# A change to a kernel

A Trainium2 kernel in raw Bass. Each change is traced through the code before it is run; then its result is given, and at the end why.

## The inputs

The reference program's inputs, by name, type and shape:

~~~text
x: float32 [8, 512, 512]
ctx_768: float32 [8, 512, 384]
L0_xattn_Wv: float32 [256, 512]
L0_xattn_bv: float32 [256]
L0_xattn_Wt: float32 [256, 384]
L0_xattn_bt: float32 [256]
L0_ffn_w1: float32 [2048, 512]
L0_ffn_conv_w: float32 [2048, 1, 3]
L0_ffn_conv_b: float32 [2048]
L0_ffn_w2: float32 [512, 2048]
L1_xattn_w_q: float32 [512, 512]
L1_xattn_b_q: float32 [512]
L1_xattn_w_k: float32 [384, 512]
L1_xattn_b_k: float32 [512]
L1_xattn_w_v: float32 [384, 512]
L1_xattn_b_v: float32 [512]
L1_xattn_w_o: float32 [512, 512]
L1_xattn_b_o: float32 [512]
L1_ffn_W_r: float32 [512, 512]
L1_ffn_W_k: float32 [512, 512]
L1_ffn_W_v: float32 [512, 512]
L1_ffn_mu_r: float32 [512]
L1_ffn_mu_k: float32 [512]
~~~

## The kernel

This version passes the check below. Parts that the changes do not touch are left out, as marked.

~~~python
from contextlib import ExitStack
import numpy as np
import concourse.bass as bass
from concourse import mybir
F32 = mybir.dt.float32
F16 = mybir.dt.float16
BF16 = mybir.dt.bfloat16
ALU = mybir.AluOpType
ACT = mybir.ActivationFunctionType
AX = mybir.AxisListType
P = 128
B, S, D = 8, 512, 512
DC, H0, F = 384, 256, 2048
NH, DH = 16, 32
TT = S // P
KD, KC, KH, KF = D // P, DC // P, H0 // P, F // P
NG = 4
# ... lines 18 to 20 left out
WS = 64.0
MROW = 3 * DH
MS = 64.0
class Tally:
    def __init__(self, sem, per, by=1):
        self.sem, self.per, self.by = sem, per, by
    def count(self, b, k):
        return b * (self.per * self.by) + k * self.by + 1
    def wait(self, eng, b, k):
        n = self.count(b, k)
        if isinstance(n, int) and n <= 1:
            return
        eng.wait_ge(self.sem, n)
        if not isinstance(n, int) and eng.engine in (mybir.EngineType.Pool, mybir.EngineType.DVE, mybir.EngineType.SP):
            eng.nop(nofuse=True)
# ... lines 36 to 48 left out
def program(nc, x_d, ctx_d, wv_d, bv_d, wt_d, bt_d, w1_d, cw_d, cb_d, w2_d,
            wq_d, bq_d, wk_d, bk_d, wvv_d, bvv_d, wo_d, bo_d, wr_d, wkk_d, wvo_d, mur_d, muk_d, out_d):
    with ExitStack() as ctx:
        X = ctx.enter_context(nc.sbuf_tensor("X", [P, B * TT * D], F32))
        ident = ctx.enter_context(nc.sbuf_tensor("ident", [P, P], F32))
        ones = ctx.enter_context(nc.sbuf_tensor("ones", [P, P], F32))
        mhalf = ctx.enter_context(nc.sbuf_tensor("mhalf", [P, TT], F32))
        pairs = [ctx.enter_context(nc.psum_tensor(f"bank{i}", [P, 2, 512], F32)) for i in range(4)]
# ... lines 57 to 61 left out
        env = dict(nc=nc, X=X, ident=ident, ones=ones, mhalf=mhalf, banks=banks, pairs=pairs, tile=tile, sems=sems)
        sm = lambda n, shape, dt=F32: ctx.enter_context(nc.sbuf_tensor("sm_" + n, shape, dt))
        env.update(zz=sm("zz", [P, 2 * KD * (S + 1)], F16), cx=sm("cx", [P, 4 * KD * S], F16),
                   wq=sm("wq", [P, 2 * KD * D], F16), wkv=sm("wkv", [P, 4 * KC * D], F16),
                   mu=sm("mu", [P, 2 * KD]), omu=sm("omu", [P, 2 * KD]))
        rows_of = lambda x, lo, hi: x[:, lo * S:hi * S].rearrange("p (c s) -> p c s", s=S)
        zz, cx = env["zz"], env["cx"]
        env.update(rows_of=rows_of, zh=rows_of(zz, 0, KD), zl=rows_of(zz, KD, 2 * KD),
                   cf=cx[:, 0:2 * KC * S].bitcast(F32).rearrange("p (c s) -> p c s", s=S),
                   ch=rows_of(cx, 2 * KC, 3 * KC), cl=rows_of(cx, 3 * KC, 4 * KC),
                   z=env["wkv"][:, 0:2 * TT * D].bitcast(F32).rearrange("p (q d) -> p q d", d=D))
        with ExitStack() as ffn:
            raw = [ffn.enter_context(nc.sbuf_tensor(n, [P, k], F32))
# ... lines 75 to 88 left out
        softmax_attention(env, ctx_d, bq_d, bk_d, wvv_d, bvv_d, wo_d, bo_d, wr_d, wkk_d, mur_d, muk_d)
# ... lines 90 to 94 left out
def norm_tools(env, a, sem, tally, load=None, parts=False):
# ... lines 96 to 107 left out
    def normalise(e, b, tiles=range(TT)):
# ... lines 109 to 111 left out
        for q in tiles:
            e.tensor_scalar(z[:, q, :], tile(b, q), mv[:, q, 0:1], rstd[:, q:q + 1],
                            ALU.subtract, ALU.mult).then_inc(s_z.sem, 1)
# ... lines 115 to 137 left out
def load_split(items, s_raw, s_hi, s_lo):
    def sync(e, which=range(len(items))):
        for n in which:
            src, stage, hi, lo = items[n]
            e.dma_start(stage.rearrange("p (c n) -> p c n", n=src.shape[2]), src).then_inc(s_raw[n], 16)
    def scalar(e, which=range(len(items))):
        for n in which:
            src, stage, hi, lo = items[n]
            e.wait_ge(s_raw[n], 16)
            e.activation(hi, stage, ACT.Copy, scale=WS).then_inc(s_hi, 1)
    def vector(e, which=range(len(items))):
        for n in which:
            src, stage, hi, lo = items[n]
            e.wait_ge(s_hi, n + 1)
            e.scalar_tensor_tensor(lo, stage, WS, hi, ALU.mult, ALU.subtract).then_inc(s_lo, 1)
# ... lines 153 to 156 left out
def cosine_attention(env, x_d, ctx_d, wv_d, bv_d, wt_d, bt_d, raw, w1_d, w2_d, cw_d, cb_d):
    nc, X, tile, banks, ident, ones = (env[k] for k in ("nc", "X", "tile", "banks", "ident", "ones"))
    with ExitStack() as ctx:
        sb = lambda n, shape, dt=F32: ctx.enter_context(nc.sbuf_tensor("a_" + n, shape, dt))
        sem = lambda n: env["sems"]["a"][n]
# ... lines 162 to 185 left out
        s_hi, s_lo, s_bias, s_const, s_ws = (sem(n) for n in ("hi", "lo", "bias", "const", "ws"))
        s_raw, LOADED = [sem(f"raw{i}") for i in range(2)], 32
# ... lines 188 to 199 left out
        ws, wa, wvec = load_split([
            (wt_d.rearrange("(c p) n -> p c n", p=P), stage[:, KD * H0:(KD + KC) * H0], wth[:, :], wtl[:, :]),
            (wv_d.rearrange("(c p) n -> p c n", p=P), stage[:, 0:KD * H0], wvh[:, :], wvl[:, :])],
            s_raw, s_hi, s_lo)
# ... lines 204 to 228 left out
        def _(e):
            e.memset(ident[:, :], 0.0).then_inc(s_const, 1)
            e.memset(ones[:, :], 1.0).then_inc(s_const, 1)
# ... lines 232 to 237 left out
            def context(b):
                s_ch.wait(e, b, 1)
                e.tensor_tensor(cl[:, :, :], cf[:, :, :], ch[:, :, :], ALU.subtract).then_inc(s_cl.sem, 1)
            def split(b, i):
# ... lines 242 to 245 left out
                e.tensor_tensor(pl[:, m, :], pf[:, m, :], ph[:, m, :], ALU.subtract).then_inc(s_pl.sem, 1)
# ... lines 247 to 250 left out
            def centre(b):
                s_rstd.wait(e, b, 1)
                e.tensor_tensor(nmr[:, :], mv[:, :, 0], rstd[:, :], ALU.mult).then_inc(s_nmr.sem, 1)
                s_nmr.wait(e, b, 1)
                e.tensor_scalar(nmr[:, :], nmr[:, :], -1.0, None, ALU.mult).then_inc(s_nmr.sem, 1)
# ... lines 256 to 273 left out
        def _(e):
            def high(b, c):
                s_proj.wait(e, b, 0)
                s_T.wait(e, b, c + 1)
                e.activation(zh[:, c, :], T[c][:, :], ACT.Copy).then_inc(s_zh.sem, 1)
            def project(b, i):
# ... lines 280 to 285 left out
                e.activation(pf[:, m, :], bank[:, :], ACT.Identity, bias=bias[:, m:m + 1], scale=1 / WS)\
                    .then_inc(s_pf.sem, 1)
                e.activation(sq[:, m, :], bank[:, :], ACT.Square, bias=bias[:, m:m + 1], scale=1 / WS)\
                    .then_inc(s_sq.sem, 1)
                s_pf.wait(e, b, i + 1)
                e.activation(ph[:, m, :], pf[:, m, :], ACT.Copy).then_inc(s_ph.sem, 1)
            def normalised(b, q):
                s_nmr.wait(e, b, 2)
                s_T.wait(e, b, 0)
                e.activation(z[:, q, :], tile(b, q), ACT.Identity, bias=nmr[:, q:q + 1], scale=rstd[:, q:q + 1])\
                    .then_inc(s_z.sem, 1)
            def context(b):
                s_cf.wait(e, b, 1)
                s_proj.wait(e, b, KH - 2 * KH)
                e.activation(ch[:, :, :], cf[:, :, :], ACT.Copy).then_inc(s_ch.sem, 1)
# ... lines 301 to 312 left out
            for c in range(KD):
                high(0, c)
            e.wait_ge(s_bias, 64)
            def rescaled(q):
                s_am.wait(e, 0, 3)
                e.activation(z[:, q, :], z[:, q, :], ACT.Copy, scale=s1[:, q:q + 1], bias=ROUND)\
                    .then_inc(s_r1.sem, 1)
            def settled(i):
                e.wait_ge(s_wt, 2 * (i + 1))
                piece = slice(i * F, (i + 1) * F)
                e.activation(w1q[:, piece], raw[0][:, piece], ACT.Copy, bias=-ROUND)
            def high_f(c):
                s_proj.wait(e, B, 0)
                f_T.wait(e, 0, c + 1)
                e.activation(zh[:, c, :], T[c][:, :], ACT.Copy).then_inc(s_zh.sem, 1)
            e.wait_ge(s_const, 6)
            for n, (r, src) in enumerate(zip(raw, (w1_d, w2_d))):
                e.dma_start(r[:, 0:KD * F].rearrange("p (c n) -> p c n", n=src.shape[1]),
                            src.rearrange("(c p) n -> p c n", p=P)).then_inc(s_raw[n], 16)
            def step(b, last):
# ... lines 333 to 343 left out
                if not last:
# ... lines 345 to 348 left out
                    for c in range(KD):
                        high(b + 1, c)
# ... lines 351 to 355 left out
        def _(e):
            def low(b, c):
                s_zh.wait(e, b, c + 1)
                e.tensor_tensor(zl[:, c, :], T[c][:, :], zh[:, c, :], ALU.subtract).then_inc(s_zl.sem, 1)
            def weights(b):
                for i, k in SUMS.get(b, ()):
                    n = KD * F // PARTS[i]
                    e.wait_ge(s_raw[i], LOADED)
# ... lines 364 to 369 left out
            def weight_scale(i):
                e.wait_ge(s_wp, i + 1)
                e.tensor_scalar(wm[:, i:i + 1], NV[:, 8 + i:9 + i], 1.0 / (F * D), 1e-5, ALU.mult, ALU.max).then_inc(s_wm, 1)
# ... lines 373 to 375 left out
            def conv_scales():
                e.wait_ge(s_bias, 64)
                e.tensor_scalar(cwm[:, :], cw[:, :], wm[:, 0:1], None, ALU.mult)
            def quantised(i):
                piece = raw[0][:, i * F:(i + 1) * F]
                e.wait_ge(s_ws, PARTS[0])
                e.tensor_scalar(piece, piece, wr[:, 0:1], 1.0, ALU.mult, ALU.min).then_inc(s_wt, 1)
                e.wait_ge(s_wt, 2 * i + 1)
                e.tensor_scalar(piece, piece, -1.0, ROUND, ALU.max, ALU.add).then_inc(s_wt, 1)
            def token_scales():
# ... lines 386 to 388 left out
                e.tensor_scalar(rs1[:, :], am[:, :], 1e-5, 1.0 / 127.0, ALU.max, ALU.mult).then_inc(s_am.sem, 1)
                s_am.wait(e, 0, 2)
                e.reciprocal(s1[:, :], rs1[:, :]).then_inc(s_am.sem, 1)
            def rescale(q):
                s_r1.wait(e, 0, q + 1)
                e.tensor_scalar(z[:, q, :], z[:, q, :], ROUND, rs1[:, q:q + 1], ALU.subtract, ALU.mult)\
                    .then_inc(s_r2.sem, 1)
            def low_f(c):
                s_zh.wait(e, B, c + 1)
                e.tensor_tensor(zl[:, c, :], T[c][:, :], zh[:, c, :], ALU.subtract).then_inc(s_zl.sem, 1)
# ... lines 399 to 408 left out
            def weight(b, q):
                s_y.wait(e, b, q - 1)
                e.tensor_scalar(w[:, q % 2, :], NT[:, :], rv[:, q:q + 1], 1.0 / EPS_DEN, ALU.mult, ALU.min)\
                    .then_inc(s_w.sem, 1)
            def weigh(b, q):
# ... lines 414 to 416 left out
                e.tensor_tensor(y[:, q % 2, :], DB[q][:, :], w[:, q % 2, :], ALU.mult).then_inc(s_y.sem, 1)
# ... lines 418 to 465 left out
        def _(e):
            e.wait_ge(s_const, 4)
            def project(b, i):
# ... lines 469 to 472 left out
                if i == KH:
                    s_zl.wait(e, b, KD)
                    if b == 0:
                        e.wait_ge(s_lo, 2)
# ... lines 477 to 487 left out
            def norms_t(b):
                s_w.wait(e, b, 0)
                s_sq.wait(e, b, KH)
                for m in range(KH):
                    last = e.matmul(NT[:, :], ones[:, :], sq[:, KH + m, :], start=(m == 0), stop=(m == KH - 1))
                last.then_inc(s_norm.sem, 1)
            def norms_v(b, tiles):
# ... lines 495 to 498 left out
                for q in tiles:
                    for m in range(KH):
                        last = e.matmul(NV[:, q:q + 1], sq[:, m, q * P:(q + 1) * P], ones[:, 0:1],
# ... lines 502 to 513 left out
            def total(i):
                e.wait_ge(s_ws, sum(PARTS) + 2 if i else PARTS[0] + 1)
                s_root.wait(e, B - 1 if i else 2, 2)
                e.matmul(NV[:, 8 + i:9 + i], ones[:, :], totals[:, i:i + 1], start=True, stop=True).then_inc(s_wp, 1)
# ... lines 518 to 530 left out
            e.wait_ge(s_lo, 1)
# ... lines 532 to 547 left out
def ternary_ffn(env, raw, w2_d, ctx_d, wq_d, wk_d):
    nc, X, banks, ident, ones = (env[k] for k in ("nc", "X", "banks", "ident", "ones"))
    tile = lambda b, q: env["tile"](0 if isinstance(b, int) and b == B else b, q)
    with ExitStack() as ctx:
        sb = lambda n, shape, dt=F32: ctx.enter_context(nc.sbuf_tensor("f_" + n, shape, dt))
        sem = lambda n: env["sems"]["f"][n]
# ... lines 554 to 559 left out
        NG, NQ = 8, 8
# ... lines 561 to 645 left out
        def _(e):
            e.memset(shift[:, :], RAISE).then_inc(s_c, 1)
            e.memset(nshift[:, :], -SHIFT).then_inc(s_c, 1)
            def scaled(b, odd, r):
# ... lines 650 to 652 left out
                e.tensor_tensor(o, o, s2b[:, :], ALU.mult).then_inc(s_u.sem, 1)
# ... lines 654 to 658 left out
            def centre(b):
                s_rstd.wait(e, b, 1)
                e.tensor_tensor(nmr[:, :], mv[:, :, 0], rstd[:, :], ALU.mult).then_inc(s_nmr.sem, 1)
                s_nmr.wait(e, b, 1)
                e.tensor_scalar(nmr[:, :], nmr[:, :], -1.0, None, ALU.mult).then_inc(s_nmr.sem, 1)
# ... lines 664 to 682 left out
        def _(e):
            def high(b, odd, c, bank):
                s_h.wait(e, b - 1, 0)
                s_T.wait(e, b, c + 1)
                e.activation(zh(odd, c), bank[:, :], ACT.Copy).then_inc(s_zh.sem, 1)
            def middle(b, odd, j):
                s_g.wait(e, b, j - NY + 1)
                s_h.wait(e, b, j + 1)
                e.activation(y[j % NY], hb(odd, j), ACT.Identity, bias=cb[:, j:j + 1],
                             scale=cwm[:, 3 * j + 1:3 * j + 2]).then_inc(s_y.sem, 1)
            def late(b, odd, j):
                p = nsplit(j)
                s_c3.wait(e, b, p + 1 - NTP if odd or p >= NTP else min(p - 1, 0))
                e.activation(t[:, (p + odd) % NTP, 0:S - 1], hb(odd, j)[:, 1:S], ACT.Copy,
                             scale=cwm[:, 3 * j + 2:3 * j + 3]).then_inc(s_t.sem, 1)
# ... lines 698 to 708 left out
            def whole(b, odd, r):
                slot(e, b, r)
                s_u.wait(e, b, r + 1)
                e.activation(gq[:, r % NQ, :], g(odd, ORDER[r]), ACT.Copy, bias=RAISE).then_inc(s_ga.sem, 1)
            def rescaled(b, q):
                s_am.wait(e, b, 3)
                e.activation(z[:, q, :], z[:, q, :], ACT.Copy, scale=s1[:, q:q + 1], bias=ROUND)\
                    .then_inc(s_r1.sem, 1)
            def normalised(b, q):
                s_nmr.wait(e, b, 2)
                s_T.wait(e, b, 0)
                e.activation(z[:, q, :], tile(b, q), ACT.Identity, bias=nmr[:, q:q + 1], scale=rstd[:, q:q + 1])\
                    .then_inc(s_z.sem, 1)
            def spread_out(b):
                s_u.wait(e, b, 0)
                s_bc.wait(e, b, 1)
                e.activation(s2b[:, :], AB[:, :], ACT.Copy).then_inc(s_s2b.sem, 1)
            def settled(i):
                e.wait_ge(s_wt, 2 * (i + 1))
                last = e.activation(w2q[:, i * F:(i + 1) * F], w2raw[:, i * F:(i + 1) * F], ACT.Copy, bias=-ROUND)
                if i == KD - 1:
                    last.then_inc(s_wq, 1)
            def step(b, odd, has_a, has_c, ahead, ahead2, extra=False):
                for j in range(KF):
# ... lines 733 to 752 left out
                    if has_a and not has_c and j == 1:
                        e.wait_ge(s_ws, 1)
                        e.activation(w2sum[:, :], AB[:, :], ACT.Copy).then_inc(s_wq, 1)
# ... lines 756 to 761 left out
                    if ahead or extra:
                        for c in in_step(lambda c: (10, 11, 11, 12)[c] if c < KD else -1, j):
                            high(b + 1, 1 - odd, c, zbank(c))
            e.wait_ge(s_c, 2)
            e.activation(ident16[:, :], ident[:, :], ACT.Copy).then_inc(s_c, 1)
# ... lines 767 to 773 left out
            for n, r in enumerate((raw_q, raw_k)):
                e.activation(next_h[n], r, ACT.Copy, scale=WS).then_inc(s_wq, 1)
            spread_out(B - 1)
            for r in range(KF):
                e.wait_ge(s_tm, r + 1)
                slot(e, B - 1, r)
                e.activation(gq[:, r % NQ, :], g(1, ORDER[r]), ACT.Copy, bias=RAISE).then_inc(s_ga.sem, 1)
            e.wait_ge(s_wd, 48)
            s_c3.wait(e, B - 1, NSPLIT)
            e.activation(ch, cf, ACT.Copy).then_inc(s_wq, 1)
        @block.vector
        def _(e):
            def ratio(i):
                piece = w2raw[:, i * F:(i + 1) * F]
                e.tensor_scalar(piece, piece, wr[:, 1:2], 1.0, ALU.mult, ALU.min).then_inc(s_wt, 1)
# ... lines 789 to 792 left out
            def token_scales(b):
# ... lines 794 to 796 left out
                e.tensor_scalar(rs1[:, :], am[:, :], 1e-5, 1.0 / 127.0, ALU.max, ALU.mult).then_inc(s_am.sem, 1)
                s_am.wait(e, b, 2)
                e.reciprocal(s1[:, :], rs1[:, :]).then_inc(s_am.sem, 1)
            def rescale(b, q):
                s_r1.wait(e, b, q + 1)
                e.tensor_scalar(z[:, q, :], z[:, q, :], ROUND, rs1[:, q:q + 1], ALU.subtract, ALU.mult)\
                    .then_inc(s_r2.sem, 1)
            def low(b, odd, c, bank):
                s_zh.wait(e, b, c + 1)
                e.tensor_tensor(zl(odd, c), bank[:, :], zh(odd, c), ALU.subtract).then_inc(s_zl.sem, 1)
# ... lines 807 to 810 left out
            def taps(b, odd, j):
                s_y.wait(e, b, j + 1)
                h, o = hb(odd, j), y[j % NY]
                if j in DIRECT:
                    e.scalar_tensor_tensor(o[:, 0:S - 1], h[:, 1:S], cwm[:, 3 * j + 2:3 * j + 3], o[:, 0:S - 1],
                                           ALU.mult, ALU.add).then_inc(s_c2.sem, 1)
# ... lines 817 to 819 left out
                e.scalar_tensor_tensor(o[:, 1:S], h[:, 0:S - 1], cwm[:, 3 * j:3 * j + 1], o[:, 1:S],
                                       ALU.mult, ALU.add).then_inc(s_c1.sem, 1)
# ... lines 822 to 835 left out
            def scales(b):
# ... lines 837 to 840 left out
                e.tensor_scalar(q2[:, :], am2[:, :], 1e-5, 1.0 / 127.0, ALU.max, ALU.mult).then_inc(s_am2.sem, 1)
# ... lines 842 to 844 left out
            def residual(b, odd, q):
                s_rs2.wait(e, b, 1)
                s_l2.wait(e, b, KF + q)
                e.scalar_tensor_tensor(tile(b, q), OB[q][:, :], rs2[:, odd, q:q + 1], tile(b, q),
                                       ALU.mult, ALU.add).then_inc(s_res.sem, 1)
            def back(b, odd):
                s_am2.wait(e, b, 2)
                s_res.wait(e, b - 1, 0)
                e.tensor_scalar(rs2[:, odd, :], q2[:, :], wm[:, 1:2], None, ALU.mult)\
# ... lines 854 to 904 left out
            e.wait_ge(s_s2b.sem, s_s2b.count(B - 1, 1))
            for r in range(KF):
                o = g(1, ORDER[r])
                e.tensor_tensor(o, o, s2b[:, :], ALU.mult).then_inc(s_tm, 1)
            s_T.wait(e, B, KD)
            for n, r in enumerate((raw_q, raw_k)):
                e.wait_ge(s_wq, 3 + n)
                e.scalar_tensor_tensor(next_l[n], r, WS, next_h[n], ALU.mult, ALU.subtract).then_inc(s_tm, 1)
# ... lines 913 to 915 left out
        def _(e):
# ... lines 917 to 994 left out
            for r in range(KF):
                e.wait_ge(s_ga.sem, s_ga.count(B - 1, r + 1))
                products(r)
def softmax_attention(env, ctx_d, bq_d, bk_d, wv_d, bv_d, wo_d, bo_d, wr_d, wkk_d, mur_d, muk_d):
    nc, X, tile, banks, pairs, ident, ones = (env[k] for k in ("nc", "X", "tile", "banks", "pairs", "ident", "ones"))
# ... lines 1000 to 1013 left out
    SLOT = (0, 4, 8, 4)
    END_BANK, END_UNITS = (6, 7, 2, 3), (8, 10, 12, 14)
    with ExitStack() as ctx:
        sb = lambda n, shape, dt=F32: ctx.enter_context(nc.sbuf_tensor("s_" + n, shape, dt))
        sem = lambda n: env["sems"]["s"][n]
        tally = lambda n, per, by=1: Tally(sem(n), per, by)
        z = sb("z", [P, TT, D])
        a = dict(st=sb("st", [P, TT, 6]), mv=sb("mv", [P, TT, 2]), ve=sb("ve", [P, TT]), rstd=sb("rstd", [P, TT]),
                 z=z)
        zz, cx, wq, wkv, mu, omu = (env[k] for k in ("zz", "cx", "wq", "wkv", "mu", "omu"))
        rows_of, zh, zl, cf, ch, cl = (env[k] for k in ("rows_of", "zh", "zl", "cf", "ch", "cl"))
        qkh = (rows_of(cx, 4 * KC, 4 * KC + 2), sb("qkh", [P, 2, S], F16))
        qkl = rows_of(cx, 4 * KC + 2, 4 * KC + 4)
        part_w = lambda x, k, i: x[:, i * k * D:(i + 1) * k * D]
        wh = dict(q=part_w(wq, KD, 0), k=part_w(wkv, KC, 0), v=part_w(wkv, KC, 2), o=sb("woh", [P, KD * D], F16)[:, :])
        wl = dict(q=part_w(wq, KD, 1), k=part_w(wkv, KC, 1), v=part_w(wkv, KC, 3), o=sb("wol", [P, KD * D], F16)[:, :])
        bq, bk, bv, bo = sb("bq", [P, NG]), sb("bk", [P, NG]), sb("bv", [P, NG]), sb("bo", [P, D])
        qkf = sb("qkf", [P, S])
        QA, KA = sb("QA", [P, NG, 4, S], F16), sb("KA", [P, NG, 4, S], F16)
        V = sb("V", [P, NG, TT, 4 * DH])
        mx, mrow = sb("mx", [P, 4, TT]), sb("mrow", [4 * TT, P], F16)
        E = sb("E", [P, 12, S])
        AT = sb("AT", [P, 2, S])
        ath, atl = sb("ath", [P, NG, S], F16), sb("atl", [P, NG, S], F16)
        zf = zz[:, :].bitcast(F32).rearrange("p (c s) -> p c s", s=S + 1)
        xh, xl = rows_of(cx, 0, 2 * KD), rows_of(cx, 2 * KD, 4 * KD)
        flat = lambda x: x.rearrange("p m h s -> p (m h s)").bitcast(F32)
# ... lines 1041 to 1046 stand in the diff
        q_bank = lambda m: 6 if m in (1, 2) else 7
        v_bank = lambda m: 7 if m == 1 else 6
        s_hi, s_lo, s_b, s_c = (sem(n) for n in ("hi", "lo", "b", "c"))
        s_raw = [sem(f"raw{i}") for i in range(4)]
        s_cf = tally("cf", 1, 16)
        s_zh, s_zl, s_ch, s_cl = tally("zh", KD), tally("zl", KD), tally("ch", KC), tally("cl", 1)
        s_p, s_qkf, s_qkh, s_qkl = (tally(n, 2 * NG) for n in ("p", "qkf", "qkh", "qkl"))
        s_vp, s_V = tally("vp", NG), tally("V", NG)
        s_sh = [[tally(f"sh{n}{m}", NSH, 16) for n in "qk"] for m in range(NG)]
        s_mx, s_red = tally("mx", TT * NG), tally("red", 2 * TT * NG)
        s_mT, s_mrow = tally("mT", NG), tally("mrow", NG)
        s_md = [tally(f"md{m}", 1, 16) for m in range(NG)]
        s_sc, s_ex, s_pv = tally("sc", 16 * NG), tally("ex", 16 * NG), tally("pv", 16 * NG)
        s_sum, s_dn, s_av = tally("sum", 4 * NG), tally("dn", 8 * NG), tally("av", NG)
        s_rc, s_an = tally("rc", 2 * NG), tally("an", NG)
        s_ab, s_ah, s_al = (tally(n, NG) for n in ("ab", "ah", "al"))
        s_o, s_res, s_bo = tally("o", TT), tally("res", TT), tally("bo", TT)
        s_part, s_xf, s_xh, s_xl = (tally(n, 2 * KD) for n in ("part", "xf", "xh", "xl"))
        norm_env = dict(env, tile=lambda b, q: tile(0 if isinstance(b, int) and b == B else b, q))
        stats, moments, normalise, ln_p, chunk, ln_t, s_T, s_z, s_rstd = norm_tools(norm_env, a, sem, tally, parts=True)
        es = E[:, :, :].rearrange("p u s -> p (u s)")
        ws, wa, wvec = load_split([(d.rearrange("(c p) n -> p c n", p=P), st[:, o:o + k * D], wh[n][:, :], wl[n][:, :])
                                   for n, k, d, st, o in (("v", KC, wv_d, es, 0), ("o", KD, wo_d, es, KD * D))],
                                  s_raw, s_hi, s_lo)
# ... lines 1071 to 1088 left out
        def stack(e, b, m, w):
            if w == 0:
                s_sc.wait(e, b, 16 * (m + 1) - 16 * NG)
# ... lines 1092 to 1094 left out
            high = qkh[m % 2]
            parts = ((high, high, qkl), (high, qkl, high))[w]
            for i in range(3):
                for h in range(4):
                    e.dma_start(dst[i * DH:(i + 1) * DH, m, h, :], parts[i][h * DH:(h + 1) * DH, w, :])\
# ... lines 1100 to 1102 left out
        def _(e):
# ... lines 1104 to 1107 left out
            def maximum_row(b, m):
                s_mrow.wait(e, b, m + 1)
                s_sc.wait(e, b, 16 * (m + 1) - 16 * NG)
                e.dma_start(QA[MROW:MROW + 1, m, :, :].rearrange("o h (q n) -> o (h q) n", n=P), mrow[:, :])\
                    .then_inc(s_md[m].sem, 16)
            def step(b, m, first, last):
                proj, nxt, div, late = what(b, m, first, last)
                if m == 0 and not last:
                    context(b + 1)
                maximum_row(b, m)
                if nxt and not (first and m == 0):
                    stack(e, *nxt, 1)
                if proj:
                    stack(e, *proj, 0)
                if last and m == 2:
                    e.wait_ge(s_sc.sem, s_sc.count(b, 16 * 2))
                    e.wait_ge(s_raw[2], 32)
                    e.dma_start(raw_k.rearrange("p (c n) -> p c n", n=D), wkk_d.rearrange("(c p) n -> p c n", p=P))\
                        .then_inc(s_raw[2], 16)
            for dst, src in ((bq, bq_d), (bk, bk_d)):
                e.dma_start(dst[:, :], src).then_inc(s_b, 16)
            ws(e, (0,))
            stack(e, 0, 0, 0)
            for dst, src in ((bv, bv_d), (bo, bo_d)):
                e.dma_start(dst[:, :], src).then_inc(s_raw[3], 16)
            ws(e, (1,))
            stack(e, 0, 1, 0)
            stack(e, 0, 1, 1)
            e.dma_start(mu[:, 0:KD], muk_d).then_inc(s_raw[2], 16)
# ... lines 1137 to 1145 stand in the diff
                s_ch.wait(e, b, KC)
                e.tensor_tensor(cl[:, :, :], cf[:, :, :], ch[:, :, :], ALU.subtract).then_inc(s_cl.sem, 1)
            def low(b, m, w):
                s_sh[(m - 1) % NG][w].wait(e, b, NSH if m else 0)
                s_qkh.wait(e, b, 2 * m + w + 1)
                e.tensor_tensor(qkl[:, w, :], qkf[:, :], qkh[m % 2][:, w, :], ALU.subtract).then_inc(s_qkl.sem, 1)
            def summed(b, m, p, i):
                into, other = (E[:, s + 2 * i:s + 2 * i + 2, :] for s in SLOT[2 * p:2 * p + 2])
                s_pv.wait(e, b, 16 * m + 8 * p + 4)
                s_ex.wait(e, b, 16 * m + 8 * p + 4 + 2 * i + 2)
                e.tensor_tensor(into, into, other, ALU.add).then_inc(s_sum.sem, 1)
            def divided(b, m):
                s_o.wait(e, b, 0)
                s_ah.wait(e, b, m + 1)
                e.tensor_tensor(atl[:, m, :], AT[:, m % 2, :], ath[:, m, :], ALU.subtract).then_inc(s_al.sem, 1)
            def mixed(i):
                s_vp.wait(e, B - 1, NG)
                for w in range(2):
                    s_sh[NG - 1][w].wait(e, B - 1, NSH)
                s_xh.wait(e, 0, i + 1)
                e.tensor_tensor(xl[:, i, :], xf[i % 3], xh[:, i, :], ALU.subtract).then_inc(s_xl.sem, 1)
            def step(b, m, first, last):
                proj, nxt, div, late = what(b, m, first, last)
                if div:
                    summed(*div, 1, 0)
                if m == 3:
                    divided(b, 0)
                if div:
                    summed(*div, 1, 1)
# ... lines 1175 to 1180 left out
                summed(b, m, 0, 0)
                if m == 1 and late:
                    divided(*late)
                if m == 2:
                    summed(b, m, 0, 1)
                if proj:
                    low(*proj, 1)
                if last and m == 1:
                    s_p.wait(e, b, 2 * NG - 1)
                    e.memset(zf[:, :, 0:1], 0.0).then_inc(s_c, 1)
                    e.wait_ge(s_raw[2], 32)
                    e.tensor_scalar(omu[:, :], mu[:, :], -1.0, 1.0, ALU.mult, ALU.add).then_inc(s_c, 1)
                if m == 0:
                    ln_p(e, b + 1)
                if m != 2:
                    summed(b, m, 0, 1)
                if late and (m == 0 or m == 3 and not last):
                    divided(*late)
                if last and m == 3:
                    mixed(0)
                    mixed(1)
                e.tensor_tensor(tile(b, m), tile(b, m), bo[:, :], ALU.add).then_inc(s_bo.sem, 1)
                if last and m == 3:
                    divided(b, 2)
            context(0)
            low(0, 0, 0)
            low(0, 0, 1)
            s_qkl.wait(e, 0, 2)
            e.memset(KA[MROW:MROW + 1, :, :, :], MS).then_inc(s_c, 1)
            e.wait_ge(s_c, 1)
            low(0, 1, 0)
# ... lines 1212 to 1219 stand in the diff
                e.wait_ge(s_ah.sem, s_ah.count(B - 1, NG) + q)
                cols = slice(q * P, (q + 1) * P)
                e.tensor_tensor(atl[:, NG - 1, cols], AT[:, 1, cols], ath[:, NG - 1, cols], ALU.subtract)\
                    .then_inc(s_al.sem, 1)
        @block.scalar
        def _(e):
            def high(b, c, bank):
                s_p.wait(e, b, -1)
                s_T.wait(e, b, c + 1)
                e.activation(zh[:, c, :], bank[:, :], ACT.Copy).then_inc(s_zh.sem, 1)
            def context(b, c):
                s_cf.wait(e, b, 1)
                s_vp.wait(e, b, 0)
                e.activation(ch[:, c, :], cf[:, c, :], ACT.Copy).then_inc(s_ch.sem, 1)
            def queries(b, m, w, bank=None):
                s_qkl.wait(e, b, 2 * m + w)
                s_p.wait(e, b, 2 * m + w + 1)
                e.activation(qkf[:, :], (bank or (R7 if w else banks[q_bank(m)]))[:, :], ACT.Identity, bias=(bq, bk)[w][:, m:m + 1],
                             scale=1 / WS).then_inc(s_qkf.sem, 1)
                s_sh[(m - 2) % NG][w].wait(e, b, NSH if m >= 2 else 0)
                s_mx.wait(e, b, TT * (m - 1))
                s_qkf.wait(e, b, 2 * m + w + 1)
                e.activation(qkh[m % 2][:, w, :], qkf[:, :], ACT.Copy).then_inc(s_qkh.sem, 1)
            def values(b, m, bank=None):
                s_pv.wait(e, b, 16 * (m + 1) - 16 * NG)
                s_vp.wait(e, b, m + 1)
                e.activation(V[:, m, :, :], (bank or banks[v_bank(m)])[:, :].rearrange("p (t d) -> p t d", t=TT), ACT.Copy, scale=1 / WS)\
                    .then_inc(s_V.sem, 1)
            def exponential(b, m, u, nxt):
                k, h = divmod(u, 4)
                if k == 0:
                    s_dn.wait(e, b, 8 * m - 4)
# ... lines 1252 to 1254 left out
                if k == 2:
                    s_dn.wait(e, b, 8 * m)
# ... lines 1257 to 1259 left out
                e.wait_ge(s_sc.sem, s_sc.count(b, 16 * m + u + 1))
                e.activation(E[:, SLOT[k] + h, :], s_bank(u, nxt)[:, :], ACT.Exp, scale=1.0 / float(np.sqrt(DH)))\
                    .then_inc(s_ex.sem, 1)
            def numerators(b, m):
                s_al.wait(e, b, m - 1)
                e.wait_ge(s_pv.sem, s_pv.count(b, 16 * (m + 1)))
                e.activation(AT[:, m % 2, :], NUM[:, :], ACT.Copy).then_inc(s_av.sem, 1)
            def divided(b, m):
                e.wait_ge(s_an.sem, s_an.count(b, m + 1))
# ... lines 1269 to 1271 left out
                e.activation(ath[:, m, :], AT[:, m % 2, :], ACT.Copy).then_inc(s_ah.sem, 1)
            def rows(b, m):
                s_mT.wait(e, b, m + 1)
                s_md[(m - 1) % NG].wait(e, b, 1 if m else 0)
                e.activation(mrow[:, :], MX[0][0:4 * TT, 0:P], ACT.Copy, scale=-1.0 / MS).then_inc(s_mrow.sem, 1)
            def shifted(c):
                s_p.wait(e, B - 1, 2 * NG - 1)
                s_T.wait(e, B, c + 1)
                e.activation(zf[:, c, 1:S + 1], R7[:, :], ACT.Copy).then_inc(s_zh.sem, 1)
            def mix(i):
                if i < KD:
                    c = i
                    if i == 0:
                        e.wait_ge(s_sc.sem, s_sc.count(B - 1, 16 * 2))
                        e.wait_ge(s_c, 3)
                        s_vp.wait(e, B - 1, NG)
                    s_zh.wait(e, B, c + 1)
                    s_xf.wait(e, 0, max(i - 1, 0))
                    e.activation(part[i % 2], zf[:, c, 0:S], ACT.Copy, scale=omu[:, i:i + 1]).then_inc(s_part.sem, 1)
                if i:
                    s_xf.wait(e, 0, i)
                    e.activation(xh[:, i - 1, :], xf[(i - 1) % 3], ACT.Copy).then_inc(s_xh.sem, 1)
            def step(b, m, first, last):
                proj, nxt, div, late = what(b, m, first, last)
                rows(b, m)
                if first and m == 0:
                    e.wait_ge(s_lo, 2)
                    e.wait_ge(s_raw[3], 32)
# ... lines 1300 to 1312 left out
                for u in range(UNITS):
                    exponential(b, m, u, nxt)
                    for c in range(KD):
                        if m == 1 and u <= T_AT[c] < u + 1:
                            if last:
                                shifted(c)
                            else:
                                high(b + 1, c, R7)
# ... lines 1321 to 1328 left out
                    if late and u == 7 and m == 1:
                        divided(*late)
                    if proj and u == (11 if m == 2 else 7):
                        queries(*proj, 1)
                    if u == 11 and m == 0:
                        values(b, 2)
                    if u == 11 and m == 3 and not last:
                        values(b + 1, 0)
                    if late and u == 11 and (m == 0 or m == 3 and not last):
                        divided(*late)
                if last and m == 3:
                    divided(b, 2)
            e.wait_ge(s_b, 32)
            queries(0, 0, 0, R6)
            queries(0, 0, 1)
            wa(e, (0,))
            stack(e, 0, 0, 1)
            for m in range(2):
                values(0, m, MX[m])
            queries(0, 1, 0, R6)
            queries(0, 1, 1)
            wa(e, (1,))
# ... lines 1351 to 1360 stand in the diff
                e.wait_ge(s_an.sem, s_an.count(B - 1, NG) + q)
# ... lines 1362 to 1367 stand in the diff
                s_zh.wait(e, b, c + 1)
                e.tensor_tensor(zl[:, c, :], bank[:, :], zh[:, c, :], ALU.subtract)\
                    .then_inc(s_zl.sem, 1)
            def maxima(b, m, q):
                s_mT.wait(e, b, m)
                s_mx.wait(e, b, TT * m + q + 1)
                for i in range(2):
                    e.tensor_reduce(mx[:, 2 * i:2 * i + 2, q], MAXED[i][:, :, :], AX.X, ALU.max).then_inc(s_red.sem, 1)
            def reciprocals(b, m, i, n):
                s_dn.wait(e, b, 8 * (m + 1))
                e.reciprocal(DEN[:, i * n:(i + 1) * n], DEN[:, i * n:(i + 1) * n]).then_inc(s_rc.sem, 1)
            def divide(b, m):
                s_av.wait(e, b, m + 1)
                s_rc.wait(e, b, 2 * (m + 1))
                e.tensor_tensor(AT[:, m % 2, :], AT[:, m % 2, :], DEN[:, :], ALU.mult).then_inc(s_an.sem, 1)
            def residual(b, q, bank=R6):
                s_bo.wait(e, b, q + 1)
                s_o.wait(e, b, q + 1)
                e.scalar_tensor_tensor(tile(b, q), bank[:, :], 1 / WS, tile(b, q), ALU.mult, ALU.add)\
                    .then_inc(s_res.sem, 1)
            def mix(i):
                s_part.wait(e, 0, i + 1)
# ... lines 1390 to 1392 left out
                e.scalar_tensor_tensor(xf[i % 3], zf[:, i % KD, 1:S + 1], mu[:, i:i + 1], part[i % 2],
                                       ALU.mult, ALU.add).then_inc(s_xf.sem, 1)
            def step(b, m, first, last):
# ... lines 1396 to 1398 left out
                for u in range(UNITS):
                    if last and m == 3:
                        if u == 1:
                            e.wait_ge(s_raw[2], 48)
                            s_p.wait(e, b, 2 * NG - 1)
                            e.tensor_scalar(mixed_h[0][0], raw_k, WS, None, ALU.mult).then_inc(s_lo, 1)
                            e.wait_ge(s_lo, 3)
                            e.scalar_tensor_tensor(mixed_h[0][1], raw_k, WS, mixed_h[0][0], ALU.mult, ALU.subtract)\
                                .then_inc(s_lo, 1)
                        if u in XF_UNITS:
                            mix(XF_UNITS.index(u))
                    if u in RES_AT[m] and not first:
                        residual(b - 1, RES_AT[m][u])
                    if nxt and u % 4 == 0:
                        maxima(*nxt, u // 4)
                    for c in range(KD):
                        if m == 1 and not last and u - 1 < T_AT[c] <= u:
                            low(b + 1, c, R7)
                    if div:
                        for i in RC_AT[m].get(u, ()):
                            reciprocals(*div, i, S // 2)
                    if div and u == AN_AT:
                        divide(*div)
                    if m == 0:
                        for q in STATS_AT.get(u, ()):
                            stats(e, b + 1, q)
                        if u == MOMENTS_AT:
                            moments(e, b + 1)
                    if m == 1 and u in NORM_AT:
                        normalise(e, b + 1, (NORM_AT.index(u),))
            wvec(e, (0,))
            for q in range(TT):
# ... lines 1431 to 1448 stand in the diff
            def take(i):
                t, b, k = reader[i]
                t.wait(e, b, k)
            def product(bank, wide_h, wide_l, tall_h, tall_l, c, n):
                e.matmul(bank, wide_h(c), tall_h(c), start=(c == 0), stop=False)
                e.matmul(bank, wide_h(c), tall_l(c), start=False, stop=False)
                return e.matmul(bank, wide_l(c), tall_h(c), start=False, stop=(c == n - 1))
            def queries(b, m, w, c, bank=None):
                bank = bank or (7 if w else q_bank(m))
                n, k, xh, xl = (("q", KD, zh, zl), ("k", KC, ch, cl))[w]
                if c == 0:
                    if m == 0:
                        (s_zl, s_cl)[w].wait(e, b, (KD, 1)[w])
                    if bank in reader:
                        take(bank)
                    reader[bank] = (s_qkf, b, 2 * m + w + 1)
                cols = lambda x: lambda c: x[n][:, c * D + m * P:c * D + (m + 1) * P]
                last = product(banks[bank][:, :], cols(wh), cols(wl), lambda c: xh[:, c, :], lambda c: xl[:, c, :], c, k)
                if c == k - 1:
                    last.then_inc(s_p.sem, 1)
            def values(b, m, t, i=None):
# ... lines 1470 to 1478 left out
                if t == TT - 1:
                    last.then_inc(s_vp.sem, 1)
            def maxima(b, m, q):
                if q == 0:
                    e.wait_ge(s_qkh.sem, s_qkh.count(b, 2 * m + 2))
                    s_mrow.wait(e, b, m)
                s_red.wait(e, b, 2 * (TT * m + q))
                high = qkh[m % 2]
                for h in range(4):
                    head = slice(h * DH, (h + 1) * DH)
                    last = e.matmul(MX[h][:, :], high[head, 0, q * P:(q + 1) * P], high[head, 1, :], start=True, stop=True)
                last.then_inc(s_mx.sem, 1)
            def rows(b, m):
                s_ex.wait(e, b, 16 * m - 3)
                e.wait_ge(s_red.sem, s_red.count(b, 2 * TT * (m + 1)))
                e.transpose(MX[0][0:4 * TT, 0:P], mx[:, :, :].rearrange("p h q -> p (h q)"), ident[:, :]).then_inc(s_mT.sem, 1)
            def score(b, m, u, nxt):
                t, h = divmod(u, 4)
                if u == 0:
                    for w in range(2):
                        e.wait_ge(s_sh[m][w].sem, s_sh[m][w].count(b, NSH))
                    e.wait_ge(s_md[m].sem, s_md[m].count(b, 1))
                if nxt and h % 2 == 0:
                    e.wait_ge(s_red.sem, s_red.count(nxt[0], 2 * (TT * nxt[1] + t) + h // 2 + 1))
                if not nxt:
                    s_ex.wait(e, b, 16 * m + u - 1)
                e.matmul(s_bank(u, nxt)[:, :], KA[0:MROW + 1, m, h, t * P:(t + 1) * P], QA[0:MROW + 1, m, h, :],
                         start=True, stop=True).then_inc(s_sc.sem, 1)
            def attend(b, m, t):
                if t == 0:
                    s_av.wait(e, b, m)
                e.wait_ge(s_ex.sem, s_ex.count(b, 16 * m + 4 * t + 4))
                for h in range(4):
                    e.matmul(NUM[h * DH:(h + 1) * DH, :], V[:, m, t, h * DH:(h + 1) * DH], E[:, SLOT[t] + h, :],
                             start=(t == 0), stop=(t == TT - 1)).then_inc(s_pv.sem, 1)
            def denominators(b, m, p):
                if p == 0:
                    s_an.wait(e, b, m)
                e.wait_ge(s_sum.sem, s_sum.count(b, 4 * m + 2 * p + 2))
                for h in range(4):
                    e.matmul(DEN[h * DH:(h + 1) * DH, :], ones[:, 0:DH], E[:, SLOT[2 * p] + h, :], start=(p == 0), stop=(p == 1))\
                        .then_inc(s_dn.sem, 1)
# ... lines 1521 to 1526 left out
            def output(b, q, c, i=6, end=False):
                if end:
                    e.wait_ge(s_al.sem, s_al.count(b, c + 1) + (q if c == NG - 1 else 0))
                elif q == 0:
                    s_al.wait(e, b, c + 1)
                if c == 0:
                    if i < 4:
                        e.wait_ge(s_red.sem, s_red.count(b, 2 * TT * NG))
                        e.wait_ge(s_ex.sem, s_ex.count(b, 16 * (NG - 1)))
# ... lines 1536 to 1543 left out
            def step(b, m, first, last):
# ... lines 1545 to 1571 left out
                if first and m == 0:
                    s_V.wait(e, 0, 2)
                    e.wait_ge(s_lo, 2)
                between(-1)
                for u in range(UNITS):
                    t, h = divmod(u, 4)
                    if nxt and h == 0:
                        if t == 0:
                            s_mrow.wait(e, b, m + 1)
                        e.wait_ge(s_ex.sem, s_ex.count(b, 16 * m + 4 * t))
                        maxima(*nxt, t)
                    if t and h == 0:
                        attend(b, m, t - 1)
                    if div and u == 0:
                        attend(*div, TT - 1)
                        denominators(*div, 0)
                    if div and u == 4 * DN_TILE[m]:
                        denominators(*div, 1)
                    between(u - 0.5)
                    score(b, m, u, nxt)
                    between(u)
            for m in range(2):
                for w, k in ((0, KD), (1, KC)):
                    for c in range(k):
                        queries(0, m, w, c, 6 + w)
            e.wait_ge(s_lo, 1)
            for m in range(2):
                for t in range(TT):
                    values(0, m, t, m)
            s_V.wait(e, 0, 2)
# ... lines 1602 to 1610 stand in the diff
def channel_mix(env, wvo_d, out_d):
    nc, X, tile, banks, ident = (env[k] for k in ("nc", "X", "tile", "banks", "ident"))
    with ExitStack() as ctx:
        sb = lambda n, shape, dt=F32: ctx.enter_context(nc.sbuf_tensor("m_" + n, shape, dt))
        sem = lambda n: env["sems"]["m"][n]
        tally = lambda n, per, by=1: Tally(sem(n), per, by)
        a = dict(st=sb("st", [P, TT, 6]), mv=sb("mv", [P, TT, 2]), ve=sb("ve", [P, TT]), rstd=sb("rstd", [P, TT]),
                 z=sb("z", [P, TT, D]))
        zz, cx, wq, wkv, mu, omu = (env[k] for k in ("zz", "cx", "wq", "wkv", "mu", "omu"))
        stage = sb("stage", [P, KD * D])
        zf = zz[:, :].bitcast(F32).rearrange("p (c s) -> p c s", s=S + 1)
        part, xf = sb("part", [P, 2, S]), sb("xf", [P, 3, S])
        xh, xl = (cx[:, k * 2 * KD * S:(k + 1) * 2 * KD * S].rearrange("p (c s) -> p c s", s=S) for k in range(2))
        kf, kk = sb("kf", [P, 2, S]), sb("kk", [P, 3, S])
        kh, kl = sb("kh", [P, KD, S], F16), sb("kl", [P, KD, S], F16)
        r, y = sb("r", [P, TT, D]), sb("y", [P, 2, D])
        wh = [wq[:, 0:KD * D], wkv[:, 0:KD * D], sb("wvh", [P, KD * D], F16)[:, :]]
        wl = [wq[:, KD * D:], wkv[:, KD * D:2 * KD * D], sb("wvl", [P, KD * D], F16)[:, :]]
        T, KB, RB, VB = banks[0:2], banks[2:4], banks[4:6], banks[6:8]
        s_hi, s_lo = sem("hi"), sem("lo")
        s_raw = [sem("raw")]
        s_zf = tally("zf", KD)
        s_part, s_xf, s_xh, s_xl = (tally(n, 2 * KD) for n in ("part", "xf", "xh", "xl"))
        s_kp, s_kf, s_kk, s_kh, s_kl = (tally(n, KD) for n in ("kp", "kf", "kk", "kh", "kl"))
        s_rp, s_r, s_vp, s_y, s_x = (tally(n, TT) for n in ("rp", "r", "vp", "y", "x"))
        s_out = tally("out", 1, 16)
        ln_v, ln_p, ln_t, s_T, s_z = norm_tools(env, a, sem, tally)
        ws, wa, wvec = load_split([(wvo_d.rearrange("(c p) n -> p c n", p=P), stage[:, :], wh[2], wl[2])], s_raw, s_hi, s_lo)
# ... lines 1639 to 1652 left out
        def _(e):
            def mixed(b, first=0):
                for i in range(first, 2 * KD):
                    s_xh.wait(e, b, i + 1)
                    e.tensor_tensor(xl[:, i, :], xf[:, i % 3, :], xh[:, i, :], ALU.subtract).then_inc(s_xl.sem, 1)
            def squared(b):
                s_vp.wait(e, b, 0)
                for m in range(KD):
                    s_kh.wait(e, b, m + 1)
                    e.tensor_tensor(kl[:, m, :], kk[:, m % 3, :], kh[:, m, :], ALU.subtract).then_inc(s_kl.sem, 1)
# ... lines 1663 to 1673 left out
        def _(e):
            def transposed(b):
                s_xf.wait(e, b, 0)
                for c in range(KD):
                    s_T.wait(e, b, c + 1)
                    e.activation(zf[:, c, 1:S + 1], T[c % 2][:, :], ACT.Copy).then_inc(s_zf.sem, 1)
            def mix(b, i, begun=0):
                if i < 2 * KD:
# ... lines 1682 to 1684 left out
                    e.activation(part[:, i % 2, :], zf[:, c, 0:S], ACT.Copy, scale=omu[:, i:i + 1])\
                        .then_inc(s_part.sem, 1)
                if i > begun:
# ... lines 1688 to 1692 left out
                    e.activation(xh[:, i - 1, :], xf[:, (i - 1) % 3, :], ACT.Copy).then_inc(s_xh.sem, 1)
            def keys(b):
                s_vp.wait(e, b, 0)
                for m in range(KD):
                    s_kk.wait(e, b, max(m - 1, 0))
                    s_kp.wait(e, b, m + 1)
                    e.activation(kf[:, m % 2, :], KB[m % 2][:, :], ACT.Relu, scale=1 / WS).then_inc(s_kf.sem, 1)
# ... lines 1700 to 1703 left out
                    e.activation(kh[:, m, :], kk[:, m % 3, :], ACT.Copy).then_inc(s_kh.sem, 1)
            def gate(b, q):
                s_y.wait(e, b, 0)
                s_rp.wait(e, b, q + 1)
                e.activation(r[:, q, :], RB[q % 2][:, :], ACT.Sigmoid, scale=1 / WS).then_inc(s_r.sem, 1)
# ... lines 1709 to 1727 left out
        def _(e):
            def mix(b, i):
# ... lines 1730 to 1732 left out
                e.scalar_tensor_tensor(xf[:, i % 3, :], zf[:, c, 1:S + 1], mu[:, i:i + 1], part[:, i % 2, :],
                                       ALU.mult, ALU.add).then_inc(s_xf.sem, 1)
            def gated(b, q):
                s_r.wait(e, b, q + 1)
                s_vp.wait(e, b, q + 1)
                s_x.wait(e, b, max(q - 1, 0))
                e.scalar_tensor_tensor(y[:, q % 2, :], VB[q % 2][:, :], 1 / WS, r[:, q, :], ALU.mult, ALU.mult)\
# ... lines 1740 to 1761 left out
        def _(e):
# ... lines 1763 to 1784 left out
            def values(b):
                for q in range(TT):
# ... lines 1787 to 1790 left out
                    product(VB[q % 2][:, :], rows(kh), rows(kl), lambda c: wh[2][:, c * D:(c + 1) * D],
                            lambda c: wl[2][:, c * D:(c + 1) * D], KD).then_inc(s_vp.sem, 1)
            def step(b, last, first=False):
# ... lines 1794 to 1797 left out
                if first:
                    e.wait_ge(s_lo, 1)
# ... lines 1800 to 1837 left out
~~~

## The check

Each version is built for the chip and then run in the instruction-level simulator with its race detector on. The run must end, and the outputs must be finite and agree with the reference within bounds. A version can fail by a data race, a semaphore race, a deadlock, NaN or inf, wrong values, a read of memory that it has not written, or a refusal by the build. The simulator fills memory that was never written with NaN and refuses most reads of bytes that still belong to an earlier tile.

## Change 1, to the kernel above

~~~diff
--- before.py
+++ after.py
@@ -1041,6 +1041,7 @@
         raw_k, raw_r = flat(QA[:, 0:2, :, :]), flat(QA[:, 2:4, :, :])
         part = [flat(KA[:, 0:1, :, :])[:, k * S:(k + 1) * S] for k in range(2)]
         xf = [flat(KA[:, 1:2, :, :])[:, k * S:(k + 1) * S] for k in range(2)] + [qkf[:, :]]
+        HALF = KD * D // 2
         mixed_h = [(wq[:, 0:KD * D], wq[:, KD * D:]), (wkv[:, 0:KD * D], wkv[:, KD * D:2 * KD * D])]
         MX, MAXED, NUM, DEN, R6, R7 = banks[0:4], pairs[0:2], banks[4], banks[5], banks[6], banks[7]
         s_bank = lambda u, nxt: MX[u % (4 if nxt else 2)]
@@ -1137,9 +1138,11 @@
             e.dma_start(mu[:, KD:2 * KD], mur_d).then_inc(s_raw[2], 16)
             credit(e, env, "m")
             steps(step, e)
-            e.wait_ge(s_sc.sem, s_sc.count(B - 1, 16 * NG))
-            e.dma_start(raw_r.rearrange("p (c n) -> p c n", n=D), wr_d.rearrange("(c p) n -> p c n", p=P))\
-                .then_inc(s_raw[3], 16)
+            for k in range(2):
+                e.wait_ge(s_sc.sem, s_sc.count(B - 1, 16 * (NG - 1 + k)))
+                e.dma_start(raw_r[:, k * HALF:(k + 1) * HALF].rearrange("p (c n) -> p c n", n=D),
+                            wr_d[k * KD // 2 * P:(k + 1) * KD // 2 * P, :].rearrange("(c p) n -> p c n", p=P))\
+                    .then_inc(s_raw[(3, 0)[k]], 16)
         @block.gpsimd
         def _(e):
             def context(b):
@@ -1212,8 +1215,6 @@
             low(0, 1, 1)
             e.wait_ge(s_raw[3], 32)
             steps(step, e)
-            summed(B - 1, NG - 1, 1, 0)
-            summed(B - 1, NG - 1, 1, 1)
             mixed(2)
             mixed(3)
             for q in range(TT):
@@ -1351,10 +1352,6 @@
             e.wait_ge(s_c, 1)
             steps(step, e, unrolled=True)
             numerators(B - 1, NG - 1)
-            e.wait_ge(s_raw[3], 48)
-            s_p.wait(e, B - 1, 2 * NG)
-            s_vp.wait(e, B - 1, NG)
-            e.activation(mixed_h[1][0], raw_r, ACT.Copy, scale=WS).then_inc(s_hi, 1)
             s_o.wait(e, B - 1, 0)
             for q in range(TT):
                 cols = slice(q * P, (q + 1) * P)
@@ -1362,6 +1359,10 @@
                 e.activation(AT[:, 1, cols], AT[:, 1, cols], ACT.Identity, bias=bv[:, NG - 1:NG]).then_inc(s_ab.sem, 1)
                 e.wait_ge(s_ab.sem, s_ab.count(B - 1, NG) + q)
                 e.activation(ath[:, NG - 1, cols], AT[:, 1, cols], ACT.Copy).then_inc(s_ah.sem, 1)
+            e.wait_ge(s_raw[0], 32)
+            s_p.wait(e, B - 1, 2 * NG)
+            s_vp.wait(e, B - 1, NG)
+            e.activation(mixed_h[1][0][:, HALF:], raw_r[:, HALF:], ACT.Copy, scale=WS).then_inc(s_hi, 1)
         @block.vector
         def _(e):
             def low(b, c, bank):
@@ -1431,18 +1432,24 @@
                 maxima(0, 0, q)
             wvec(e, (1,))
             steps(step, e, unrolled=True)
+            e.wait_ge(s_raw[3], 48)
+            s_p.wait(e, B - 1, 2 * NG)
+            s_vp.wait(e, B - 1, NG)
+            high, low_r, raw_0 = mixed_h[1][0][:, :HALF], mixed_h[1][1][:, :HALF], raw_r[:, :HALF]
+            e.tensor_scalar(high, raw_0, WS, None, ALU.mult).then_inc(s_lo, 1)
+            e.wait_ge(s_lo, 5)
+            e.scalar_tensor_tensor(low_r, raw_0, WS, high, ALU.mult, ALU.subtract).then_inc(s_lo, 1)
             s_av.wait(e, B - 1, NG)
             for i in range(TT):
                 cols = slice(i * P, (i + 1) * P)
                 reciprocals(B - 1, NG - 1, i, P)
                 e.wait_ge(s_rc.sem, s_rc.count(B - 1, 2 * (NG - 1) + i + 1))
                 e.tensor_tensor(AT[:, 1, cols], AT[:, 1, cols], DEN[:, cols], ALU.mult).then_inc(s_an.sem, 1)
-            e.wait_ge(s_hi, 3)
-            s_p.wait(e, B - 1, 2 * NG)
-            e.scalar_tensor_tensor(mixed_h[1][1], raw_r, WS, mixed_h[1][0], ALU.mult, ALU.subtract)\
-                .then_inc(s_lo, 1)
             for q in range(TT):
                 residual(B - 1, q, banks[END_BANK[q]])
+            e.wait_ge(s_hi, 3)
+            e.scalar_tensor_tensor(mixed_h[1][1][:, HALF:], raw_r[:, HALF:], WS, mixed_h[1][0][:, HALF:], ALU.mult, ALU.subtract)\
+                .then_inc(s_lo, 1)
         @block.tensor
         def _(e):
             reader = {}
@@ -1602,9 +1609,13 @@
             for q in range(TT):
                 maxima(0, 0, q)
             steps(step, e)
+            denominators(B - 1, NG - 1, 0)
+            for h in range(4):
+                e.matmul(DEN[h * DH:(h + 1) * DH, :], ones[:, 0:DH], E[:, SLOT[2] + h, :], start=False, stop=False)
             attend(B - 1, NG - 1, TT - 1)
-            denominators(B - 1, NG - 1, 0)
-            denominators(B - 1, NG - 1, 1)
+            for h in range(4):
+                e.matmul(DEN[h * DH:(h + 1) * DH, :], ones[:, 0:DH], E[:, SLOT[3] + h, :], start=False, stop=True)\
+                    .then_inc(s_dn.sem, 1)
             for c in range(2, NG):
                 for q in range(TT):
                     output(B - 1, q, c, END_BANK[q], True)
~~~

### Trace

1. Inventory, in diff order.
 - `HALF = KD * D // 2` = 1024.
 - SP: the single `raw_r` DMA becomes two half DMAs, gated by `s_sc`, incrementing `s_raw[3]` and `s_raw[0]`.
 - GpSimd: two `summed(B - 1, NG - 1, 1, i)` calls go (E slots 8..11 and 4..7, `s_sum`).
 - ScalarE: the whole-width `mixed_h[1][0]` conversion goes, and a second-half conversion comes after the q loop.
 - VectorE: the first half is converted high and low before the division loop (`s_lo`). The second-half low comes after the residuals.
 - TensorE: the last denominators are formed from three terms, around `attend(B - 1, NG - 1, TT - 1)`.

2. DMA geometry. `raw_r` is `flat(QA[:, 2:4, :, :])`: 2·4·512 = 4096 fp16, or 2048 fp32. Columns 0..1023 are therefore exactly QA group 2, and 1024..2047 group 3. For k=0 the source is rows 0..255 (`0*4//2*128` to `1*4//2*128`), for k=1 rows 256..511. Each rearranges to [128, 2, 512], and the destination half to [128, 2, 512]. The two halves match the old layout c = 0,1 and 2,3.

3. Can the k=0 DMA overwrite QA group 2 while scores still read it? Its wait is `s_sc.count(B - 1, 16 * 3)` = 7·64 + 48 + 1 = 497. The +1 is the credit that every Tally count carries. Scores of m=2 are units 32..47, so 48 finished scores cover the last reader. Score m=2 itself waited on `s_sh[2]` and `s_md[2]`, so earlier DMA writes to that group have landed. The k=1 wait is count 64, after the last reader of group 3, whose row DMA is covered by `s_md[3]`. Both halves are ordered.

4. Semaphores of those DMAs. `s_raw[3]` stands at 32 from bv and bo; k=0 takes it to 48, and VectorE waits 48. `s_raw[0]` stands at 16 from `ws(e, (0,))`; k=1 takes it to 32, and ScalarE waits 32. Could the new increment meet the old `>= 16` wait? That wait is in `wa(e, (0,))`, before ScalarE's steps; the k=1 DMA needs all the last batch's scores, which need exponentials from those steps. The old wait lies strictly earlier. The two DMAs share no semaphore, so partial counts, which the Trainium skill warns about under "DMA: Bandwidth & Descriptors", cannot mix.

5. Removed GpSimd sums. `denominators(B-1, 3, 0)` waits `s_sum.count(b, 14)`. In GpSimd's step m=3, `summed(*div, 1, 0)` and `(…, 1, 1)` bring group 2 to 12, then `summed(b, 3, 0, 0)` and `(…, 0, 1)` bring 14. The p=1 call, which wanted 16, is no longer issued. The printed waits ask nothing above 14 for the last group. In the old order GpSimd reached these two sums only after `divided(b, 2)` at the end of its `steps`, which waits for the `s_ah` increment that ScalarE makes after its last exponential; so the exponentials' left-out lines, which finished under the old order too, cannot have needed them. `mixed(2)` and `mixed(3)` carry their own `s_vp`, `s_sh` and `s_xh` waits.

6. Denominator arithmetic. SLOT = (0, 4, 8, 4). After `summed(b, 3, 0, i)`, slots 0..3 hold k=0 plus k=1. Slots 8..11 hold k=2, never summed now. Slots 4..7 hold k=3 after the overwrite. The three products read `0+h` with start, `SLOT[2]+h` = 8+h, and `SLOT[3]+h` = 4+h with stop. All sixteen tiles are counted once, and each head has its own contribution.

7. Are slots 8..11 complete when TensorE reads them? The middle products have no wait of their own. In TensorE's step m=3, at u=12, `attend(b, m, 2)` waits `s_ex.count(b, 48 + 12)`, which covers units 8..11 and precedes them in the stream. The last products follow `attend(…, TT - 1)`, which waits `s_ex.count(b, 64)`, covering slots 4..7. No later E writer is printed. Those reads are closed.

8. PSUM state. DEN is bank 5; each h writes 32 partitions, one quadrant. The Trainium skill's PSUM page states that `first_mm` clears a bank × the written quadrants, so start for h=1 leaves h=0's bits alone. Every quadrant gets start once, then two accumulating writes. `attend` between them writes NUM, bank 4. The old reader of DEN is VectorE's divide of m=2; `s_an.wait(e, b, 3)` inside `denominators` still stands ahead of the start.

9. `s_dn` count. `denominators` p=0 gives 4, the middle four give none, and the last four give 4. `reciprocals` waits `8 * (m + 1)` = 32 in the batch, met only after the last h. Does that cover the uncounted middle ones? The tensor engine page says MATMULs start and complete in program order, so the later increments cover them.

10. VectorE insert. `s_lo` is 2 after the two `wvec` calls and 4 after the raw_k pair. The new `tensor_scalar` gives 5, `wait_ge(s_lo, 5)` orders the same-engine read of `high`, then 6, and the final one gives 7. Output spans: wkv columns 0..1023 and 2048..3071. These are old k high and k low weights (0..3071); `s_p` at 2·NG clears the k readers. The second halves, 1024..2047 and 3072..4095, also touch v high (from 3072); `s_vp` at NG is waited by VectorE and ScalarE. Float32 in, fp16 out in SBUF with immediates is legal on both engines.

11. Second-half low. It waits `s_hi >= 3`: two from `wa`, one from the moved activation. That activation waited `s_raw[0] >= 32`, so the DMA and the high half are visible through it. It reads and writes only `HALF:`.

12. Is there a cycle? VectorE now blocks on `s_raw[3]` 48 before the divisions. That DMA needs SP past its steps and 48 scores; neither needs the last group's reciprocals. Projections and values also precede. ScalarE blocks on `s_raw[0]` only after all `s_ah` increments, so output and residuals proceed; the DMA needs 64 scores, ahead of TensorE's tail. VectorE's last wait comes after the residuals, and ScalarE's tail does not depend on them. The chain ends.

13. Space and weighing. No buffer is added. The riskiest new access is the unwaited read of E slots 8..11 by the middle products, closed by `e.wait_ge(s_ex.sem, s_ex.count(b, 16 * m + 4 * t + 4))` in `attend` at t=2. Next is the early overwrite of QA group 2, closed by the count of 48 scores. What remains is left-out code that might use `s_raw[0]` or `s_sum`. The forecast is a pass.

Verdict before the run: it passes the check (chance of passing: 90 in 100).

### Result

The version passed the check. It also gave the right result on a Trainium2 chip.

## Why change 1 passed

A near version failed with a semaphore race:

~~~text
SemaphoreRace: SP (I-8028) increments semaphore 178:s_raw3 from 48 to 64 and is not ordered after DVE (I-12449)'s wait for it >= 48, which can be met by SP (I-8026) (incremented it to 48) and also by this update: on hardware the wait may pass after either.
~~~

From that version to this one:

~~~diff
--- before.py
+++ after.py
@@ -1143,5 +1143,5 @@
                 e.dma_start(raw_r[:, k * HALF:(k + 1) * HALF].rearrange("p (c n) -> p c n", n=D),
                             wr_d[k * KD // 2 * P:(k + 1) * KD // 2 * P, :].rearrange("(c p) n -> p c n", p=P))\
-                    .then_inc(s_raw[3], 16)
+                    .then_inc(s_raw[(3, 0)[k]], 16)
         @block.gpsimd
         def _(e):
@@ -1360,5 +1360,5 @@
                 e.wait_ge(s_ab.sem, s_ab.count(B - 1, NG) + q)
                 e.activation(ath[:, NG - 1, cols], AT[:, 1, cols], ACT.Copy).then_inc(s_ah.sem, 1)
-            e.wait_ge(s_raw[3], 64)
+            e.wait_ge(s_raw[0], 32)
             s_p.wait(e, B - 1, 2 * NG)
             s_vp.wait(e, B - 1, NG)
~~~

The easiest break was the completion signal of the split `raw_r` load. VectorE converts the first half after `e.wait_ge(s_raw[3], 48)`, while SP may already have issued the second half. The line that keeps this right is `.then_inc(s_raw[(3, 0)[k]], 16)`: the first DMA alone takes `s_raw[3]` from 32 to 48, and the second takes `s_raw[0]` from 16 to 32.

The near version used `.then_inc(s_raw[3], 16)` for both. Its message names SP's 32-to-48 and 48-to-64 updates, either of which can meet DVE's wait for 48. SP waits for scores between the two issues, never for the first DMA's completion or for VectorE. The rule comes from the message, and the DMA skill page gives the hardware reason: up to 16 engines finish independently, so two DMAs in flight on one semaphore can fill a count before the first has landed. The near version on a chip: not run.

The old wait for 16 on `s_raw[0]` is safe, since ScalarE passes it in `wa(e, (0,))` before the steps whose exponentials lead to the second load.

The other risk, E slots 8..11 read by the uncounted middle products, is closed by `attend` at t=2, which waits for 60 of the batch's 64 exponentials.

The trace in hindsight. The forecast was right. Step 4 decided it: it gave the two loads separate semaphores, counted 48 and 32, and showed the old wait on `s_raw[0]` to be earlier. Steps 6 to 9 closed the new denominator chain: three terms per quadrant, with `s_dn` reaching 32 for the batch only at the end. Step 5 rested partly on left-out exponential lines, which it argued from the former order of the sums. Step 13 left open hidden uses of `s_raw[0]` or `s_sum`; the pass shows none that the check catches.

To carry over. When one DMA is split into two that may be in flight together, check that a wait for the first half cannot be met by increments of the second. If a semaphore is reused for this, check also that its earlier waits are passed, or that the increments they count have been made, before the new DMA can be issued.
